# First raw-semaphore version of the DLRM tower: one-hot and gathered embedding lookup, grouped pairwise interaction, and a three-layer top network

A Trainium2 kernel in raw Bass, reviewed for correctness before it was run.

## The reference

~~~python
import numpy as np
import jax
import jax.numpy as jnp
def _softmax(x, axis=-1):
    return jax.nn.softmax(x, axis=axis)
def _gelu(x):
    return jax.nn.gelu(x, approximate=True)
def _silu(x):
    return jax.nn.silu(x)
def _sigmoid(x):
    return jax.nn.sigmoid(x)
def _layernorm(x, axis=-1, eps=1e-05):
    m = jnp.mean(x, axis=axis, keepdims=True)
    v = jnp.var(x, axis=axis, keepdims=True)
    return (x - m) / jnp.sqrt(v + eps)
def _scatter_add(tgt, idx, src, axis=0):
    return tgt.at[idx].add(src)
def _segment_sum(src, seg, n):
    return jax.ops.segment_sum(src, seg, n)
kernel_name = 'mk_dlrm_tower_d1_rec_r8_acc687'
def setup_inputs(seed: int=0):
    np.random.seed(seed)
    _w = jnp.asarray
    def _rec_inputs():
        import jax
        import jax.numpy as jnp
        _tk = jax.random.key(seed)
        ids = jnp.stack([jax.random.randint(jax.random.fold_in(_tk, 200 + f), (512,), 0, v, jnp.int32) for f, v in enumerate([1000, 1250, 1000, 12500, 1000, 1250, 125000, 1250, 1250, 1000, 1250, 1250, 1250, 12500, 1000, 1000, 1000, 1250, 1000, 12500, 1250, 1250, 12500, 1250, 1250, 1000])], axis=1)
        tbl_0 = 0.05 * jax.random.normal(jax.random.fold_in(_tk, 500 + 0), (1000, 128), jnp.float32)
        tbl_1 = 0.05 * jax.random.normal(jax.random.fold_in(_tk, 500 + 1), (1250, 128), jnp.float32)
        tbl_2 = 0.05 * jax.random.normal(jax.random.fold_in(_tk, 500 + 2), (1000, 128), jnp.float32)
        tbl_3 = 0.05 * jax.random.normal(jax.random.fold_in(_tk, 500 + 3), (12500, 128), jnp.float32)
        tbl_4 = 0.05 * jax.random.normal(jax.random.fold_in(_tk, 500 + 4), (1000, 128), jnp.float32)
        tbl_5 = 0.05 * jax.random.normal(jax.random.fold_in(_tk, 500 + 5), (1250, 128), jnp.float32)
        tbl_6 = 0.05 * jax.random.normal(jax.random.fold_in(_tk, 500 + 6), (125000, 128), jnp.float32)
        tbl_7 = 0.05 * jax.random.normal(jax.random.fold_in(_tk, 500 + 7), (1250, 128), jnp.float32)
        tbl_8 = 0.05 * jax.random.normal(jax.random.fold_in(_tk, 500 + 8), (1250, 128), jnp.float32)
        tbl_9 = 0.05 * jax.random.normal(jax.random.fold_in(_tk, 500 + 9), (1000, 128), jnp.float32)
        tbl_10 = 0.05 * jax.random.normal(jax.random.fold_in(_tk, 500 + 10), (1250, 128), jnp.float32)
        tbl_11 = 0.05 * jax.random.normal(jax.random.fold_in(_tk, 500 + 11), (1250, 128), jnp.float32)
        tbl_12 = 0.05 * jax.random.normal(jax.random.fold_in(_tk, 500 + 12), (1250, 128), jnp.float32)
        tbl_13 = 0.05 * jax.random.normal(jax.random.fold_in(_tk, 500 + 13), (12500, 128), jnp.float32)
        tbl_14 = 0.05 * jax.random.normal(jax.random.fold_in(_tk, 500 + 14), (1000, 128), jnp.float32)
        tbl_15 = 0.05 * jax.random.normal(jax.random.fold_in(_tk, 500 + 15), (1000, 128), jnp.float32)
        tbl_16 = 0.05 * jax.random.normal(jax.random.fold_in(_tk, 500 + 16), (1000, 128), jnp.float32)
        tbl_17 = 0.05 * jax.random.normal(jax.random.fold_in(_tk, 500 + 17), (1250, 128), jnp.float32)
        tbl_18 = 0.05 * jax.random.normal(jax.random.fold_in(_tk, 500 + 18), (1000, 128), jnp.float32)
        tbl_19 = 0.05 * jax.random.normal(jax.random.fold_in(_tk, 500 + 19), (12500, 128), jnp.float32)
        tbl_20 = 0.05 * jax.random.normal(jax.random.fold_in(_tk, 500 + 20), (1250, 128), jnp.float32)
        tbl_21 = 0.05 * jax.random.normal(jax.random.fold_in(_tk, 500 + 21), (1250, 128), jnp.float32)
        tbl_22 = 0.05 * jax.random.normal(jax.random.fold_in(_tk, 500 + 22), (12500, 128), jnp.float32)
        tbl_23 = 0.05 * jax.random.normal(jax.random.fold_in(_tk, 500 + 23), (1250, 128), jnp.float32)
        tbl_24 = 0.05 * jax.random.normal(jax.random.fold_in(_tk, 500 + 24), (1250, 128), jnp.float32)
        tbl_25 = 0.05 * jax.random.normal(jax.random.fold_in(_tk, 500 + 25), (1000, 128), jnp.float32)
        _rk = jax.random.fold_in(_tk, 7)
        r_dense_x = -0.000514642 + 1.00011 * jax.random.normal(jax.random.fold_in(_rk, 101), (512, 128), jnp.float32)
        W_top1 = 0.0456912 * jax.random.normal(jax.random.fold_in(_tk, 801), (479, 512), jnp.float32)
        W_top2 = 0.0441942 * jax.random.normal(jax.random.fold_in(_tk, 802), (512, 256), jnp.float32)
        W_top3 = 0.0625 * jax.random.normal(jax.random.fold_in(_tk, 803), (256, 1), jnp.float32)
        b_top1 = jnp.zeros((512,), jnp.float32)
        b_top2 = jnp.zeros((256,), jnp.float32)
        return (r_dense_x, ids, tbl_0, tbl_1, tbl_2, tbl_3, tbl_4, tbl_5, tbl_6, tbl_7, tbl_8, tbl_9, tbl_10, tbl_11, tbl_12, tbl_13, tbl_14, tbl_15, tbl_16, tbl_17, tbl_18, tbl_19, tbl_20, tbl_21, tbl_22, tbl_23, tbl_24, tbl_25, W_top1, b_top1, W_top2, b_top2, W_top3)
    r_dense_x, ids, tbl_0, tbl_1, tbl_2, tbl_3, tbl_4, tbl_5, tbl_6, tbl_7, tbl_8, tbl_9, tbl_10, tbl_11, tbl_12, tbl_13, tbl_14, tbl_15, tbl_16, tbl_17, tbl_18, tbl_19, tbl_20, tbl_21, tbl_22, tbl_23, tbl_24, tbl_25, W_top1, b_top1, W_top2, b_top2, W_top3 = _rec_inputs()
    def _L0_rec_setup():
        import jax, jax.numpy as jnp
        import numpy as np
        F = 26
        D = 128
        B = 2048
        _TRIU_I, _TRIU_J = np.triu_indices(F + 1, k=1)
        _TRIU_I = jnp.asarray(_TRIU_I)
        _TRIU_J = jnp.asarray(_TRIU_J)
        key = jax.random.key(seed)
        k1, k2 = jax.random.split(key)
        sparse_x = jax.random.normal(k1, (B, F, D), dtype=jnp.float32)
        dense_x = jax.random.normal(k2, (B, D), dtype=jnp.float32)
        return {'sparse_x': sparse_x, 'dense_x': dense_x}
    _L0_rec_all = _L0_rec_setup()
    _L0_rec_in = {k: v for k, v in _L0_rec_all.items() if k in ()}
    del _L0_rec_all
    return {'r_dense_x': r_dense_x, 'ids': ids, 'tbl_0': tbl_0, 'tbl_1': tbl_1, 'tbl_2': tbl_2, 'tbl_3': tbl_3, 'tbl_4': tbl_4, 'tbl_5': tbl_5, 'tbl_6': tbl_6, 'tbl_7': tbl_7, 'tbl_8': tbl_8, 'tbl_9': tbl_9, 'tbl_10': tbl_10, 'tbl_11': tbl_11, 'tbl_12': tbl_12, 'tbl_13': tbl_13, 'tbl_14': tbl_14, 'tbl_15': tbl_15, 'tbl_16': tbl_16, 'tbl_17': tbl_17, 'tbl_18': tbl_18, 'tbl_19': tbl_19, 'tbl_20': tbl_20, 'tbl_21': tbl_21, 'tbl_22': tbl_22, 'tbl_23': tbl_23, 'tbl_24': tbl_24, 'tbl_25': tbl_25, 'W_top1': W_top1, 'b_top1': b_top1, 'W_top2': W_top2, 'b_top2': b_top2, 'W_top3': W_top3}
def reference(r_dense_x, ids, tbl_0, tbl_1, tbl_2, tbl_3, tbl_4, tbl_5, tbl_6, tbl_7, tbl_8, tbl_9, tbl_10, tbl_11, tbl_12, tbl_13, tbl_14, tbl_15, tbl_16, tbl_17, tbl_18, tbl_19, tbl_20, tbl_21, tbl_22, tbl_23, tbl_24, tbl_25, W_top1, b_top1, W_top2, b_top2, W_top3):
    import jax
    import jax.numpy as jnp
    def _L0_rec_ref(sparse_x, dense_x):
        import jax, jax.numpy as jnp
        import numpy as np
        F = 26
        D = 128
        B = 2048
        _TRIU_I, _TRIU_J = np.triu_indices(F + 1, k=1)
        _TRIU_I = jnp.asarray(_TRIU_I)
        _TRIU_J = jnp.asarray(_TRIU_J)
        combined = jnp.concatenate([sparse_x, dense_x[:, None, :]], axis=1)
        interact = jnp.einsum('bfd,bgd->bfg', combined, combined)
        return interact[:, _TRIU_I, _TRIU_J]
    e = jnp.stack([tbl_0[ids[:, 0]], tbl_1[ids[:, 1]], tbl_2[ids[:, 2]], tbl_3[ids[:, 3]], tbl_4[ids[:, 4]], tbl_5[ids[:, 5]], tbl_6[ids[:, 6]], tbl_7[ids[:, 7]], tbl_8[ids[:, 8]], tbl_9[ids[:, 9]], tbl_10[ids[:, 10]], tbl_11[ids[:, 11]], tbl_12[ids[:, 12]], tbl_13[ids[:, 13]], tbl_14[ids[:, 14]], tbl_15[ids[:, 15]], tbl_16[ids[:, 16]], tbl_17[ids[:, 17]], tbl_18[ids[:, 18]], tbl_19[ids[:, 19]], tbl_20[ids[:, 20]], tbl_21[ids[:, 21]], tbl_22[ids[:, 22]], tbl_23[ids[:, 23]], tbl_24[ids[:, 24]], tbl_25[ids[:, 25]]], axis=1)
    z = _L0_rec_ref(e, r_dense_x)
    z = z.reshape(z.shape[0], -1)
    h = jnp.concatenate([z, r_dense_x], axis=1)
    h = jnp.maximum(h @ W_top1 + b_top1, 0.0)
    h = jnp.maximum(h @ W_top2 + b_top2, 0.0)
    y = h @ W_top3
    return y
_drawn_inputs = setup_inputs
def setup_inputs(seed=0):
    import zlib
    import numpy as np
    out = dict(_drawn_inputs(seed))
    spreads = {'b_top1': (0.0, 0.1), 'b_top2': (0.0, 0.1)}
    factors = {}
    for name, (base, spread) in spreads.items():
        noise = np.random.default_rng([zlib.crc32(name.encode()), seed]).standard_normal(out[name].shape)
        drawn = base * np.exp(spread * noise) if base else spread * noise
        out[name] = jnp.asarray(drawn.astype(out[name].dtype))
    for name, factor in factors.items():
        out[name] = (out[name] * factor).astype(out[name].dtype)
    return out
~~~

## The kernel

A first version; none has passed the check yet.

The kernel looks up ten small tables with one-hot fp32r matmuls on a high/low split, and fetches the other sixteen by indirect DMA followed by PE transposes. Both paths fill `vecs`, laid out as dimension by batch by slot. Interactions are computed four batch items per matmul, and the diagonal blocks are kept. A 32×32 VectorE transpose, a packing step and a PE transpose then turn them into columns for the first layer. The work of neighbouring batch tiles is pipelined over the five engines with hand-placed semaphores.

~~~python
from contextlib import ExitStack
import concourse.bass as bass
from concourse import mybir
from concourse.alu_op_type import AluOpType as ALU
F32 = mybir.dt.float32
F32R = mybir.dt.float32r
I32 = mybir.dt.int32
ACT = mybir.ActivationFunctionType
P = 128
BATCH, DIM = 512, 128
FEATS = 26
SLOTS = FEATS + 1
HID1, HID2 = 512, 256
PAIRS = SLOTS * (SLOTS - 1) // 2
ROWS = [1000, 1250, 1000, 12500, 1000, 1250, 125000, 1250, 1250, 1000, 1250, 1250, 1250,
        12500, 1000, 1000, 1000, 1250, 1000, 12500, 1250, 1250, 12500, 1250, 1250, 1000]
NUM_SELECTED = 10
SELECTED = sorted(range(FEATS), key=lambda f: (ROWS[f], f))[:NUM_SELECTED]
GATHERED = [f for f in range(FEATS) if f not in SELECTED]
FEATURE_OF = SELECTED + GATHERED + [FEATS]
TABLE_PARTS = 125
SPRAY = 112
MAX_CHUNKS = max(ROWS[f] for f in SELECTED) // TABLE_PARTS
TILES = BATCH // P
QUAD = 32
PER_GROUP = P // QUAD
GROUPS = P // PER_GROUP
COLS = SLOTS - 1
BANK = 512
GROUPS_PER_BANK = 4
GROUPS_PER_SET = 8
SETS = GROUPS // GROUPS_PER_SET
PACK = 4
PACKS = -(-len(GATHERED) // PACK)
LOW = SLOTS // 2
RECT = LOW * (SLOTS - LOW)
PAIR_CHUNKS = [(k, min(P, PAIRS - k)) for k in range(0, PAIRS, P)]
K1 = len(PAIR_CHUNKS) + 1
M1, M2 = HID1 // P, HID2 // P
def pair_order():
    order = [(i, j) for j in range(LOW, SLOTS) for i in range(LOW)]
    for m in range(1, SLOTS - LOW):
        if m < LOW:
            order += [(i, m) for i in range(m)]
        order += [(LOW + i, LOW + m) for i in range(m)]
    return order
def first_layer_rows():
    rows = []
    for s, u in pair_order():
        i, j = sorted((FEATURE_OF[s], FEATURE_OF[u]))
        rows.append(i * SLOTS - i * (i + 1) // 2 + j - i - 1)
    return rows + list(range(PAIRS, PAIRS + DIM))
EARLY = [[], [], [0], [1], [], [2], [3], [], [4], [5, 6, 7]]
NUM_EARLY = sum(map(len, EARLY))
def dlrm_kernel(nc, x_t, ids, ids_t, tables, w1, w2, small, y):
    chunks = [ROWS[f] // TABLE_PARTS for f in SELECTED]
    onehots_before = [sum(chunks[:k]) for k in range(NUM_SELECTED + 1)]
    RAW, SPLIT, HOT = 3, 2, 12
    IDS = 3
    with ExitStack() as ctx:
        def sb(name, shape, dt=F32):
            return ctx.enter_context(nc.sbuf_tensor(name, shape, dt))
        def ps(name, shape):
            return ctx.enter_context(nc.psum_tensor(name, shape, F32))
        def sem(name):
            return ctx.enter_context(nc.semaphore(name))
        ident = sb("ident", [P, P])
        row_of = sb("row_of", [P, 2, MAX_CHUNKS])
        ids_sb = sb("ids_sb", [P, TILES, FEATS], I32)
        ids_row = sb("ids_row", [P, IDS, BATCH], I32)
        raw = sb("raw", [P, RAW, MAX_CHUNKS, DIM])
        high = sb("high", [P, SPLIT, MAX_CHUNKS, DIM], F32R)
        low = sb("low", [P, SPLIT, MAX_CHUNKS, DIM], F32R)
        hot = sb("hot", [P, HOT, BATCH], F32R)
        gathered = sb("gathered", [P, TILES, len(GATHERED), DIM])
        vecs = sb("vecs", [DIM, BATCH, QUAD])
        xt_sb = sb("xt_sb", [DIM, BATCH])
        inter = sb("inter", [P, 2, COLS, GROUPS])
        square_room = sb("square_room", [P, (COLS + LOW + 1) * QUAD])
        square = square_room[:, 0:COLS * QUAD].rearrange("p (j i) -> p j i", i=QUAD)
        packed = sb("packed", [P, 2, PAIRS])
        pairs_t = sb("pairs_t", [P, 2, len(PAIR_CHUNKS), P])
        h1 = sb("h1", [P, M1, P])
        h2 = sb("h2", [P, M2, P])
        w1_sb = sb("w1_sb", [P, K1, HID1])
        w2_sb = sb("w2_sb", [P, M1, HID2])
        small_sb = sb("small_sb", [P, M1 + 2 * M2])
        b1_sb, b2_sb, w3_sb = small_sb[:, 0:M1], small_sb[:, M1:M1 + M2], small_sb[:, M1 + M2:]
        y_sb = sb("y_sb", [1, BATCH])
        ps_embed = ps("ps_embed", [P, 2, BANK])
        ps_trans = ps("ps_trans", [P, 2, BANK])
        ps_inter = ps("ps_inter", [P, 2, 2, BANK])
        ps_h1 = ps_embed[:, 0, :].rearrange("p (m b) -> p m b", m=M1)
        ps_h2 = ps_embed[:, 1, 0:M2 * P].rearrange("p (m b) -> p m b", m=M2)
        ps_y = ps_embed[0:1, 1, M2 * P:M2 * P + P]
        ids_loaded = sem("ids_loaded")
        x_loaded = sem("x_loaded")
        weights_loaded = sem("weights_loaded")
        table_loaded = [sem(f"table_loaded{i}") for i in range(RAW)]
        ids_row_loaded = [sem(f"ids_row_loaded{i}") for i in range(IDS)]
        pack_gathered = [sem(f"pack_gathered{i}") for i in range(TILES * PACKS)]
        consts_ready = sem("consts_ready")
        pads_zeroed = sem("pads_zeroed")
        high_ready = sem("high_ready")
        low_ready = sem("low_ready")
        hot_ready = sem("hot_ready")
        hot_used = sem("hot_used")
        embed_ready = sem("embed_ready")
        embed_stored = sem("embed_stored")
        dense_stored = sem("dense_stored")
        trans_ready = sem("trans_ready")
        trans_stored = sem("trans_stored")
        inter_ready = sem("inter_ready")
        inter_stored_dve = sem("inter_stored_dve")
        inter_stored_act = sem("inter_stored_act")
        squared = sem("squared")
        pairs_packed = sem("pairs_packed")
        h1_ready = sem("h1_ready")
        h1_stored = sem("h1_stored")
        h2_ready = sem("h2_ready")
        h2_stored = sem("h2_stored")
        y_ready = sem("y_ready")
        y_copied = sem("y_copied")
        y_written = sem("y_written")
        block = ctx.enter_context(nc.Block())
        def pack_features(n):
            t, g = divmod(n, PACKS)
            return t, g * PACK, min((g + 1) * PACK, len(GATHERED))
        def late_packs(t):
            if t + 1 >= TILES:
                return []
            return [n for n in range((t + 1) * PACKS, (t + 2) * PACKS) if n >= NUM_EARLY]
        def first_packs():
            return [n for n in range(PACKS) if n >= NUM_EARLY]
        def inter_block(t, s, r):
            n = t * SETS + s
            q = slice(r * QUAD, (r + 1) * QUAD)
            out = inter[q, t % 2, :, s * GROUPS_PER_SET:(s + 1) * GROUPS_PER_SET].rearrange(
                "p j (a g) -> p a g j", a=2)
            src = ps_inter[q, n % 2, :, 0:GROUPS_PER_BANK * PER_GROUP * COLS].rearrange(
                "p a (g r j) -> p a g r j", g=GROUPS_PER_BANK, r=PER_GROUP)[:, :, :, r]
            return out, src
        @block.sync
        def _(sp):
            def load_table(k):
                f, c = SELECTED[k], chunks[k]
                if k >= RAW:
                    sp.wait_ge(low_ready, k - RAW + 1)
                src = tables[f].rearrange("(p c) d -> p c d", c=c)
                sp.dma_start(raw[0:SPRAY, k % RAW, 0:c], src[0:SPRAY]).then_inc(table_loaded[k % RAW], 16)
                sp.dma_start(raw[SPRAY:TABLE_PARTS, k % RAW, 0:c],
                             src[SPRAY:TABLE_PARTS]).then_inc(table_loaded[k % RAW], 16)
            def load_ids_row(k):
                if k >= IDS:
                    sp.wait_ge(hot_ready, onehots_before[k - IDS + 1])
                f = SELECTED[k]
                sp.dma_start(ids_row[:, k % IDS], ids_t[f:f + 1, :].broadcast_to([P, BATCH])
                             ).then_inc(ids_row_loaded[k % IDS], 16)
            sp.dma_start(ids_sb[:], ids.rearrange("(t p) f -> p t f", p=P)).then_inc(ids_loaded, 16)
            for k in range(2):
                load_ids_row(k)
                load_table(k)
            sp.dma_start(xt_sb[:], x_t).then_inc(x_loaded, 16)
            for k in range(2, 4):
                load_ids_row(k)
                load_table(k)
            for c, (k0, n) in enumerate(PAIR_CHUNKS):
                sp.dma_start(w1_sb[0:n, c], w1[k0:k0 + n]).then_inc(weights_loaded, 16)
            sp.dma_start(w1_sb[:, K1 - 1], w1[PAIRS:PAIRS + DIM]).then_inc(weights_loaded, 16)
            sp.dma_start(w2_sb[:], w2.rearrange("(c p) n -> p c n", p=P)).then_inc(weights_loaded, 16)
            sp.dma_start(small_sb[:], small).then_inc(weights_loaded, 16)
            for k in range(4, NUM_SELECTED):
                load_ids_row(k)
                load_table(k)
            sp.wait_ge(y_copied, TILES)
            sp.dma_start(y, y_sb[:]).then_inc(y_written, 16)
            sp.wait_ge(y_written, 16)
        WEIGHT_DMAS = len(PAIR_CHUNKS) + 3
        @block.gpsimd
        def _(pool):
            def gather(n):
                t, f0, f1 = pack_features(n)
                for f in range(f0, f1):
                    table = tables[GATHERED[f]]
                    nc.gpsimd.indirect_dma_start(
                        gathered[:, t, f], None, table,
                        bass.IndirectOffsetOnAxis(ids_sb[:, t, GATHERED[f]:GATHERED[f] + 1], 0),
                    ).then_inc(pack_gathered[n], 16)
            for kind, c in enumerate(sorted(set(chunks))):
                nc.gpsimd.iota(row_of[:, kind, 0:c], [[1, c]], base=0, channel_multiplier=c,
                               allow_small_or_imprecise_dtypes=True).then_inc(consts_ready, 1)
            nc.gpsimd.memset(ident[:], 1.0).then_inc(consts_ready, 1)
            pool.wait_ge(consts_ready, len(set(chunks)) + 1)
            nc.gpsimd.affine_select(ident[:], ident[:], pattern=[[-1, P]], compare_op=ALU.is_equal,
                                    fill=0.0, base=0, channel_multiplier=1).then_inc(consts_ready, 1)
            pool.wait_ge(ids_loaded, 16)
            for n in range(TILES * PACKS):
                gather(n)
        NUM_CONSTS = len(set(chunks)) + 2
        @block.tensor
        def _(pe):
            trans_uses = [0]
            def trans_bank():
                n = trans_uses[0]
                trans_uses[0] += 1
                if n >= 2:
                    pe.wait_ge(trans_stored, n - 1)
                return ps_trans[:, n % 2, :].rearrange("p (f b) -> p f b", b=P)
            def transpose_pack(n):
                t, f0, f1 = pack_features(n)
                pe.wait_ge(pack_gathered[n], 16 * (f1 - f0))
                bank = trans_bank()
                for f in range(f0, f1):
                    last = nc.tensor.transpose(bank[:, f - f0], gathered[:, t, f], ident[:])
                last.then_inc(trans_ready, 1)
            def select(k):
                if k >= 2:
                    pe.wait_ge(embed_stored, k - 1)
                pe.wait_ge(high_ready, k + 1)
                pe.wait_ge(low_ready, k + 1)
                for c in range(chunks[k]):
                    n = onehots_before[k] + c
                    pe.wait_ge(hot_ready, n + 1)
                    column = hot[0:TABLE_PARTS, n % HOT]
                    nc.tensor.matmul(ps_embed[:, k % 2], high[0:TABLE_PARTS, k % SPLIT, c], column,
                                     start=(c == 0), stop=False)
                    last = nc.tensor.matmul(ps_embed[:, k % 2], low[0:TABLE_PARTS, k % SPLIT, c], column,
                                            start=False, stop=(c == chunks[k] - 1))
                    last.then_inc(hot_used, 1)
            def interact(t, s):
                n = t * SETS + s
                if n >= 2:
                    pe.wait_ge(inter_stored_dve, n - 1)
                    pe.wait_ge(inter_stored_act, n - 1)
                for g in range(GROUPS_PER_SET):
                    b0 = t * P + (s * GROUPS_PER_SET + g) * PER_GROUP
                    bank, at = divmod(g, GROUPS_PER_BANK)
                    width = PER_GROUP * COLS
                    last = nc.tensor.matmul(
                        ps_inter[:, n % 2, bank, at * width:(at + 1) * width],
                        vecs[:, b0:b0 + PER_GROUP, :], vecs[:, b0:b0 + PER_GROUP, 1:SLOTS],
                        start=True, stop=True)
                last.then_inc(inter_ready, 1)
            def transpose_pairs(t):
                pe.wait_ge(pairs_packed, t + 1)
                bank = trans_bank()
                for c, (k0, n) in enumerate(PAIR_CHUNKS):
                    last = nc.tensor.transpose(bank[0:n, c], packed[:, t % 2, k0:k0 + n], ident[:])
                last.then_inc(trans_ready, 1)
                return trans_uses[0]
            def layer1(t, pairs_use):
                if t == 0:
                    pe.wait_ge(weights_loaded, 16 * WEIGHT_DMAS)
                    pe.wait_ge(embed_stored, NUM_SELECTED)
                else:
                    pe.wait_ge(h1_stored, t)
                pe.wait_ge(trans_stored, pairs_use)
                for m in range(M1):
                    cols = slice(m * P, (m + 1) * P)
                    for c, (k0, n) in enumerate(PAIR_CHUNKS):
                        nc.tensor.matmul(ps_h1[:, m], w1_sb[0:n, c, cols], pairs_t[0:n, t % 2, c],
                                         start=(c == 0), stop=False)
                    last = nc.tensor.matmul(ps_h1[:, m], w1_sb[:, K1 - 1, cols],
                                            xt_sb[:, t * P:(t + 1) * P], start=False, stop=True)
                last.then_inc(h1_ready, 1)
            def layer2(t):
                if t >= 1:
                    pe.wait_ge(h2_stored, t)
                    pe.wait_ge(y_copied, t)
                pe.wait_ge(h1_stored, t + 1)
                for m in range(M2):
                    for c in range(M1):
                        last = nc.tensor.matmul(ps_h2[:, m], w2_sb[:, c, m * P:(m + 1) * P], h1[:, c],
                                                start=(c == 0), stop=(c == M1 - 1))
                last.then_inc(h2_ready, 1)
            def layer3(t):
                pe.wait_ge(h2_stored, t + 1)
                for c in range(M2):
                    last = nc.tensor.matmul(ps_y, w3_sb[:, c:c + 1], h2[:, c],
                                            start=(c == 0), stop=(c == M2 - 1))
                last.then_inc(y_ready, 1)
            pe.wait_ge(consts_ready, NUM_CONSTS)
            for k in range(NUM_SELECTED):
                select(k)
                for n in EARLY[k]:
                    transpose_pack(n)
            for n in first_packs():
                transpose_pack(n)
            pe.wait_ge(pads_zeroed, 1)
            pe.wait_ge(dense_stored, 1)
            pe.wait_ge(embed_stored, NUM_SELECTED)
            pairs_use = {}
            uses_before_tile = {0: trans_uses[0]}
            for t in range(TILES):
                pe.wait_ge(trans_stored, uses_before_tile[t])
                late = late_packs(t)
                for s in range(SETS):
                    interact(t, s)
                    if t >= 1:
                        if s == 0 and t >= 2:
                            layer3(t - 2)
                        if s == 1:
                            pairs_use[t - 1] = transpose_pairs(t - 1)
                        if s == 2:
                            layer1(t - 1, pairs_use[t - 1])
                        if s == 3:
                            layer2(t - 1)
                    for n in late[s::SETS]:
                        transpose_pack(n)
                uses_before_tile[t + 1] = trans_uses[0]
            layer3(TILES - 2)
            last_tile = TILES - 1
            pairs_use[last_tile] = transpose_pairs(last_tile)
            layer1(last_tile, pairs_use[last_tile])
            layer2(last_tile)
            layer3(last_tile)
        @block.scalar
        def _(act):
            trans_uses = [0]
            def split_high(k):
                act.wait_ge(table_loaded[k % RAW], 32 * (k // RAW + 1))
                if k >= SPLIT:
                    act.wait_ge(hot_used, onehots_before[k - SPLIT + 1])
                nc.scalar.activation(high[0:TABLE_PARTS, k % SPLIT, 0:chunks[k]],
                                     raw[0:TABLE_PARTS, k % RAW, 0:chunks[k]],
                                     ACT.Copy).then_inc(high_ready, 1)
            def store_embed(k):
                act.wait_ge(hot_used, onehots_before[k + 1])
                nc.scalar.activation(vecs[:, :, k], ps_embed[:, k % 2], ACT.Copy).then_inc(embed_stored, 1)
            def store_pack(n):
                t, f0, f1 = pack_features(n)
                u = trans_uses[0]
                trans_uses[0] += 1
                act.wait_ge(trans_ready, u + 1)
                slot = NUM_SELECTED + f0
                out = vecs[:, t * P:(t + 1) * P, slot:slot + f1 - f0].rearrange("d b f -> d f b")
                bank = ps_trans[:, u % 2, 0:(f1 - f0) * P].rearrange("p (f b) -> p f b", b=P)
                nc.scalar.activation(out, bank, ACT.Copy).then_inc(trans_stored, 1)
            def store_pairs(t):
                u = trans_uses[0]
                trans_uses[0] += 1
                act.wait_ge(trans_ready, u + 1)
                if t >= 2:
                    act.wait_ge(h1_ready, t - 1)
                bank = ps_trans[:, u % 2, :].rearrange("p (f b) -> p f b", b=P)
                full = len(PAIR_CHUNKS) - 1
                rest = PAIR_CHUNKS[-1][1]
                nc.scalar.activation(pairs_t[:, t % 2, 0:full], bank[:, 0:full], ACT.Copy)
                nc.scalar.activation(pairs_t[0:rest, t % 2, full], bank[0:rest, full],
                                     ACT.Copy).then_inc(trans_stored, 1)
            def store_inter(t, s):
                n = t * SETS + s
                act.wait_ge(inter_ready, n + 1)
                if s == 0 and t >= 2:
                    act.wait_ge(squared, t - 1)
                for r in (2, 3):
                    last = nc.scalar.activation(*inter_block(t, s, r), ACT.Copy)
                last.then_inc(inter_stored_act, 1)
            def store_y(t):
                act.wait_ge(y_ready, t + 1)
                nc.scalar.activation(y_sb[:, t * P:(t + 1) * P], ps_y, ACT.Copy).then_inc(y_copied, 1)
            split_high(0)
            for k in range(NUM_SELECTED):
                if k + 1 < NUM_SELECTED:
                    split_high(k + 1)
                if k == 0:
                    act.wait_ge(x_loaded, 16)
                    nc.scalar.activation(vecs[:, :, SLOTS - 1], xt_sb[:], ACT.Copy).then_inc(dense_stored, 1)
                store_embed(k)
                for n in EARLY[k]:
                    store_pack(n)
            for n in first_packs():
                store_pack(n)
            for t in range(TILES):
                late = late_packs(t)
                for s in range(SETS):
                    store_inter(t, s)
                    if t >= 1:
                        if s == 0 and t >= 2:
                            store_y(t - 2)
                        if s == 1:
                            store_pairs(t - 1)
                    for n in late[s::SETS]:
                        store_pack(n)
            store_y(TILES - 2)
            store_pairs(TILES - 1)
            store_y(TILES - 1)
        @block.vector
        def _(dve):
            def split_low(k):
                dve.wait_ge(high_ready, k + 1)
                nc.vector.tensor_sub(low[0:TABLE_PARTS, k % SPLIT, 0:chunks[k]],
                                     raw[0:TABLE_PARTS, k % RAW, 0:chunks[k]],
                                     high[0:TABLE_PARTS, k % SPLIT, 0:chunks[k]].bitcast(F32)
                                     ).then_inc(low_ready, 1)
            def make_hot(k):
                kind = sorted(set(chunks)).index(chunks[k])
                dve.wait_ge(ids_row_loaded[k % IDS], 16 * (k // IDS + 1))
                for c in range(chunks[k]):
                    n = onehots_before[k] + c
                    if n >= HOT:
                        dve.wait_ge(hot_used, n - HOT + 1)
                    nc.vector.tensor_scalar(hot[0:TABLE_PARTS, n % HOT], ids_row[0:TABLE_PARTS, k % IDS],
                                            row_of[0:TABLE_PARTS, kind, c:c + 1], None,
                                            ALU.is_equal).then_inc(hot_ready, 1)
            def store_inter(t, s):
                n = t * SETS + s
                dve.wait_ge(inter_ready, n + 1)
                for r in (0, 1):
                    last = nc.vector.tensor_copy(*inter_block(t, s, r))
                last.then_inc(inter_stored_dve, 1)
            def pack_pairs(t):
                dve.wait_ge(inter_stored_dve, SETS * (t + 1))
                dve.wait_ge(inter_stored_act, SETS * (t + 1))
                nc.vector.transpose(square, inter[:, t % 2]).then_inc(squared, 1)
                dve.wait_ge(squared, t + 1)
                out = packed[:, t % 2]
                last = nc.vector.tensor_copy(out[:, 0:RECT].rearrange("p (j i) -> p j i", i=LOW),
                                             square[:, LOW - 1:COLS, 0:LOW])
                at = RECT
                flat = square_room[:, :]
                step = LOW * QUAD + LOW
                for m in range(1, SLOTS - LOW):
                    first = (m - 1) * QUAD
                    if m < LOW:
                        out2 = out[:, at:at + 2 * m].rearrange("p (two i) -> p two i", two=2)
                        src2 = flat[:, first:first + 2 * step].rearrange("p (two x) -> p two x", two=2)
                        last = nc.vector.tensor_copy(out2, src2[:, :, 0:m])
                        at += 2 * m
                    else:
                        last = nc.vector.tensor_copy(out[:, at:at + m], flat[:, first + step:first + step + m])
                        at += m
                last.then_inc(pairs_packed, 1)
            def relu1(t):
                dve.wait_ge(h1_ready, t + 1)
                if t >= 1:
                    dve.wait_ge(h2_ready, t)
                for m in range(M1):
                    last = nc.vector.tensor_scalar(h1[:, m], ps_h1[:, m], b1_sb[:, m:m + 1], 0.0,
                                                   ALU.add, ALU.max)
                last.then_inc(h1_stored, 1)
            def relu2(t):
                dve.wait_ge(h2_ready, t + 1)
                if t >= 1:
                    dve.wait_ge(y_ready, t)
                for m in range(M2):
                    last = nc.vector.tensor_scalar(h2[:, m], ps_h2[:, m], b2_sb[:, m:m + 1], 0.0,
                                                   ALU.add, ALU.max)
                last.then_inc(h2_stored, 1)
            dve.wait_ge(consts_ready, NUM_CONSTS)
            nc.vector.memset(vecs[:, :, SLOTS:QUAD], 0.0).then_inc(pads_zeroed, 1)
            for k in range(NUM_SELECTED):
                split_low(k)
                make_hot(k)
            dve.wait_ge(weights_loaded, 16 * WEIGHT_DMAS)
            for t in range(TILES):
                for s in range(SETS):
                    store_inter(t, s)
                    if t >= 1 and s == 0 and t >= 2:
                        relu2(t - 2)
                    if t >= 1 and s == 3:
                        relu1(t - 1)
                pack_pairs(t)
            relu2(TILES - 2)
            relu1(TILES - 1)
            relu2(TILES - 1)
def kernel(**inputs):
    import numpy as np
    import concourse.bacc as bacc
    from concourse.bass_utils import run_bass_kernel_spmd as run
    a = {k: np.asarray(v) for k, v in inputs.items()}
    arrays = {
        "x_t": np.ascontiguousarray(a["r_dense_x"].T),
        "ids": np.ascontiguousarray(a["ids"]),
        "ids_t": np.ascontiguousarray(a["ids"].T),
        "w1": np.ascontiguousarray(a["W_top1"][first_layer_rows()]),
        "w2": np.ascontiguousarray(a["W_top2"]),
        "small": np.ascontiguousarray(np.concatenate(
            [a["b_top1"].reshape(M1, P).T, a["b_top2"].reshape(M2, P).T, a["W_top3"].reshape(M2, P).T], axis=1)),
    }
    for f in range(FEATS):
        arrays[f"table{f}"] = np.ascontiguousarray(a[f"tbl_{f}"])
    nc = bacc.Bacc("TRN2", target_bir_lowering=False, num_devices=1)
    dram = {name: nc.dram_tensor(name, v.shape, mybir.dt.from_np(v.dtype), kind="ExternalInput").ap()
            for name, v in arrays.items()}
    y = nc.dram_tensor("y", (1, BATCH), F32, kind="ExternalOutput").ap()
    dlrm_kernel(nc, dram["x_t"], dram["ids"], dram["ids_t"], [dram[f"table{f}"] for f in range(FEATS)],
                dram["w1"], dram["w2"], dram["small"], y)
    return run(nc, [arrays], core_ids=[0]).results[0]["y"].reshape(BATCH, 1)
~~~

## The check

The check is the build for the chip, then a run in the instruction-level simulator with its race detector on. The run must end, and the outputs must be finite and agree with the reference within bounds. The ways it can end:

A. it passes
B. a data race: two accesses to the same memory (SBUF, PSUM or DRAM) that nothing orders, a PSUM bank conflict among them
C. a semaphore race: a wait that different increments can meet, or an increment or clear that is not ordered with a wait and can change what the wait sees
D. deadlock or hang: instructions wait on each other for ever, whether the build finds the cycle, the simulator stops, or the run times out
E. NaN or inf turns up in an output or on the way
F. wrong values: finite, but they differ from the reference by more than the check allows
G. a read of memory that was never written or still holds another tile's data, or an access out of bounds
H. the build refuses the kernel: no space, an operand or instruction that the hardware rules do not allow, or a check of the builder such as low-precision accumulation
I. the chip stops the program with an error

## The review, before the run

**Space.** SBUF comes to about 203,000 bytes per partition, under the roughly 208 KiB usable. PSUM is 2 + 2 + 4 = 8 banks. Both fit.

**Lookup pipeline.**
- `chunks` is nine 8s and one 10, so there are 82 one-hots.
- `raw` is reloaded after `low_ready >= k - RAW + 1`. `split_low` itself waits for `high_ready`, so both readers are done.
- `high` is rewritten after `hot_used >= onehots_before[k - SPLIT + 1]`. `low` inherits that order through `high_ready`.
- The `hot` ring of 12 waits for `hot_used >= n - HOT + 1`.
- Each `table_loaded` semaphore gets 32 per round from two DMAs, and only the full 32 is awaited. `weights_loaded` gets 6×16, which matches `WEIGHT_DMAS`.
- `consts_ready` reaches 4 = `NUM_CONSTS`.
- SP, ACT, DVE and PE each wait only on earlier work, so no cycle was found.

**Transpose banks.** PE and ACT use `ps_trans` in the same order: eight early packs, then in tiles 1 and 2 one pairs transpose and one pack per set, then the last two pairs transposes. Use n waits for `trans_stored >= n - 1`, which is correct for two banks. `uses_before_tile` is 8, 8, 13, 18, so each tile's packs are stored before its `interact`.

**Interaction buffers.** `ps_inter` waits for both store semaphores at n - 1. DVE and ACT read the same bank at once, but on partitions 0–63 and 64–127. The Trainium skill's PSUM page says different quadrants of one bank do not collide. For `inter`, ACT waits on `squared >= t - 1`, and DVE is ordered by its own wait on `squared` in `pack_pairs`. `packed` reuse is ordered through `h1_ready`.

**Top layers.** `ps_h2` and `ps_y` share a bank. `layer2` waits for `h2_stored` and `y_copied`, and `layer3` waits for `h2_stored`, so no engine overlaps there. `h1`, `h2` and `pairs_t` each have a reader-done wait.

**Initialisation and packing.** All 32 slots of `vecs` are written before `interact`. The packing yields 182 + 156 + 13 = 351 entries and matches `pair_order()`. The longest slice ends at 1210 of 1280, and only written elements are copied. The triangular row formula is right.

**Least trusted place: batch order through the interaction.** `b0 = t * P + (s * GROUPS_PER_SET + g) * PER_GROUP` with `vecs[:, b0:b0 + PER_GROUP, :]` puts four consecutive items in one matmul. For group G and r = 0..3 the item is b = 4G + r, and its rows are partitions 32r + i. `inter_block` stores this as `inter[32r + i, j, G]`.

`nc.vector.transpose(square, inter[:, t % 2])` works on independent 32×32 blocks, as the skill's VectorE page states. It therefore gives `square[32r + G, j, i]`, so item 4G + r sits on partition 32r + G. Item 1 is on partition 32, item 2 on 64 and item 4 on 1.

Nothing restores the order:
- `pack_pairs` stays within partitions.
- `transpose_pairs` uses a plain identity.
- `store_pairs` copies `bank[:, 0:full]` straight into `pairs_t`.
- `layer1` accumulates `pairs_t[0:n, t % 2, c]` with `xt_sb[:, t * P:(t + 1) * P]`, which is in natural order.
- The host passes `r_dense_x.T` unpermuted and only reshapes `y`.

Column 32 of a tile therefore adds the pairs of item 1 to the dense features of item 32. Only the few items with 4G + r = 32r + G are right.

The size is not negligible. The 26 dense-sparse products have standard deviation 0.05·√128 ≈ 0.57, so the pairs add about 8.6 of variance before weights, against 128 for the dense input. Swapping them for another item's pairs disturbs the pre-activation by about √(17/137) ≈ 35 %. The values stay finite. None of the waits is affected, so neither a race nor a stall should appear first.

**Numerics otherwise.** The high/low split keeps the one-hot lookups close to fp32, and the other matmuls are fp32.

A 3 %, B 4 %, C 1 %, D 2 %, E 1 %, F 84 %, G 1 %, H 3 %, I 1 %

Forecast: F

## The result

The version gave wrong values.

~~~text
output 0 (512, 1): relative error 4.888e-01 (under 2e-2 is asked for); farthest at (464, 0): 0.6857898831367493 for 0.3700447082519531
~~~

## The repair

A later version passed the same check. Against the failing version:

~~~diff
--- before.py
+++ after.py
@@ -73,7 +73,7 @@
         low = sb("low", [P, SPLIT, MAX_CHUNKS, DIM], F32R)
         hot = sb("hot", [P, HOT, BATCH], F32R)
         gathered = sb("gathered", [P, TILES, len(GATHERED), DIM])
-        vecs = sb("vecs", [DIM, BATCH, QUAD])
+        vecs = sb("vecs", [DIM, TILES, GROUPS, PER_GROUP, QUAD])
         xt_sb = sb("xt_sb", [DIM, BATCH])
         inter = sb("inter", [P, 2, COLS, GROUPS])
         square_room = sb("square_room", [P, (COLS + LOW + 1) * QUAD])
@@ -132,6 +132,10 @@
             return [n for n in range((t + 1) * PACKS, (t + 2) * PACKS) if n >= NUM_EARLY]
         def first_packs():
             return [n for n in range(PACKS) if n >= NUM_EARLY]
+        def slot_of_all(s):
+            return vecs[:, :, :, :, s].rearrange("d t g r -> d t r g")
+        def by_group(columns):
+            return columns.rearrange("p (t r g) -> p t r g", t=TILES, g=GROUPS)
         def inter_block(t, s, r):
             n = t * SETS + s
             q = slice(r * QUAD, (r + 1) * QUAD)
@@ -233,12 +237,12 @@
                     pe.wait_ge(inter_stored_dve, n - 1)
                     pe.wait_ge(inter_stored_act, n - 1)
                 for g in range(GROUPS_PER_SET):
-                    b0 = t * P + (s * GROUPS_PER_SET + g) * PER_GROUP
+                    group = vecs[:, t, s * GROUPS_PER_SET + g]
                     bank, at = divmod(g, GROUPS_PER_BANK)
                     width = PER_GROUP * COLS
                     last = nc.tensor.matmul(
                         ps_inter[:, n % 2, bank, at * width:(at + 1) * width],
-                        vecs[:, b0:b0 + PER_GROUP, :], vecs[:, b0:b0 + PER_GROUP, 1:SLOTS],
+                        group, group[:, :, 1:SLOTS],
                         start=True, stop=True)
                 last.then_inc(inter_ready, 1)
             def transpose_pairs(t):
@@ -326,15 +330,15 @@
                                      ACT.Copy).then_inc(high_ready, 1)
             def store_embed(k):
                 act.wait_ge(hot_used, onehots_before[k + 1])
-                nc.scalar.activation(vecs[:, :, k], ps_embed[:, k % 2], ACT.Copy).then_inc(embed_stored, 1)
+                nc.scalar.activation(slot_of_all(k), by_group(ps_embed[:, k % 2]), ACT.Copy).then_inc(embed_stored, 1)
             def store_pack(n):
                 t, f0, f1 = pack_features(n)
                 u = trans_uses[0]
                 trans_uses[0] += 1
                 act.wait_ge(trans_ready, u + 1)
                 slot = NUM_SELECTED + f0
-                out = vecs[:, t * P:(t + 1) * P, slot:slot + f1 - f0].rearrange("d b f -> d f b")
-                bank = ps_trans[:, u % 2, 0:(f1 - f0) * P].rearrange("p (f b) -> p f b", b=P)
+                out = vecs[:, t, :, :, slot:slot + f1 - f0].rearrange("d g r f -> d f r g")
+                bank = ps_trans[:, u % 2, 0:(f1 - f0) * P].rearrange("p (f r g) -> p f r g", f=f1 - f0, g=GROUPS)
                 nc.scalar.activation(out, bank, ACT.Copy).then_inc(trans_stored, 1)
             def store_pairs(t):
                 u = trans_uses[0]
@@ -365,7 +369,7 @@
                     split_high(k + 1)
                 if k == 0:
                     act.wait_ge(x_loaded, 16)
-                    nc.scalar.activation(vecs[:, :, SLOTS - 1], xt_sb[:], ACT.Copy).then_inc(dense_stored, 1)
+                    nc.scalar.activation(slot_of_all(SLOTS - 1), by_group(xt_sb[:]), ACT.Copy).then_inc(dense_stored, 1)
                 store_embed(k)
                 for n in EARLY[k]:
                     store_pack(n)
@@ -448,7 +452,7 @@
                                                    ALU.add, ALU.max)
                 last.then_inc(h2_stored, 1)
             dve.wait_ge(consts_ready, NUM_CONSTS)
-            nc.vector.memset(vecs[:, :, SLOTS:QUAD], 0.0).then_inc(pads_zeroed, 1)
+            nc.vector.memset(vecs[:].rearrange("d t g r s -> d (t g r) s")[:, :, SLOTS:QUAD], 0.0).then_inc(pads_zeroed, 1)
             for k in range(NUM_SELECTED):
                 split_low(k)
                 make_hot(k)
~~~

## Which parts matter

Each of these was run through the same check:

- only the part of the repair at lines 76 to 76 (from `vecs = sb("vecs", [DIM, BATCH, QUAD])`) of the failing version: was refused by the build ("AssertionError: matmul output partition dimension mismatch: expected 16384 (lhsT free dimension), but got 128 /   line 487, in kernel: dlrm_kernel(nc, dram["x_t"], dram["ids"], dram["ids_t"], [dram[f"table{f}"] for f in range(FEATS)], /   line 200, in dlrm_kernel: @block.tensor")
- only the part of the repair at lines 236 to 241 (from `b0 = t * P + (s * GROUPS_PER_SET + g) * PER_GROUP`) of the failing version: was refused by the build ("IndexError: too many indices for AP: access pattern is 1-dimensional, but 3 were indexed /   line 487, in kernel: dlrm_kernel(nc, dram["x_t"], dram["ids"], dram["ids_t"], [dram[f"table{f}"] for f in range(FEATS)], /   line 200, in dlrm_kernel: @block.tensor")
- only the part of the repair at lines 336 to 337 (from `out = vecs[:, t * P:(t + 1) * P, slot:slot + f1 - f0].rearrange("d b f`) of the failing version: was refused by the build ("IndexError: too many indices for AP: access pattern is 3-dimensional, but 5 were indexed /   line 487, in kernel: dlrm_kernel(nc, dram["x_t"], dram["ids"], dram["ids_t"], [dram[f"table{f}"] for f in range(FEATS)], /   line 317, in dlrm_kernel: @block.scalar")
- the repair without its part at lines 76 to 76 (from `vecs = sb("vecs", [DIM, BATCH, QUAD])`) of the failing version: was refused by the build ("IndexError: too many indices for AP: access pattern is 1-dimensional, but 3 were indexed /   line 491, in kernel: dlrm_kernel(nc, dram["x_t"], dram["ids"], dram["ids_t"], [dram[f"table{f}"] for f in range(FEATS)], /   line 204, in dlrm_kernel: @block.tensor")
- the repair without its part at lines 236 to 241 (from `b0 = t * P + (s * GROUPS_PER_SET + g) * PER_GROUP`) of the failing version: was refused by the build ("AssertionError: matmul output partition dimension mismatch: expected 16384 (lhsT free dimension), but got 128 /   line 491, in kernel: dlrm_kernel(nc, dram["x_t"], dram["ids"], dram["ids_t"], [dram[f"table{f}"] for f in range(FEATS)], /   line 204, in dlrm_kernel: @block.tensor")
- the repair without its part at lines 329 to 329 (from `nc.scalar.activation(vecs[:, :, k], ps_embed[:, k % 2], ACT.Copy).then`) of the failing version: failed with a data race ("RaceCondition: Single-core race (core 0) / WRITE(vecs) without proper synchronization with prior op WRITE(vecs) which is Activation instruction #3, but this WRITE is only synchronized with Activation instructions through #1. / Prior Instruction I-995 : ACT Activation wait:S[x_loaded]>=16 out=[dt.float32@vecs_set+26:[[16384, 128], [4096, 4], [32, 4], [128, 32]]] in=[dt.float32@xt_sb_set:[[512, 128], [1, 512]], 0, 1, 0] func=ActivationFunctionType.Copy  update:S[dense_stored]++1")

## Why

The fault is a batch permutation between the interaction and the first layer. It has no single bad line. `interact` groups the items one way, and the 32×32 transpose in `pack_pairs` lays them out another way.

**The lines**
- `b0 = t * P + (s * GROUPS_PER_SET + g) * PER_GROUP` with `vecs[:, b0:b0 + PER_GROUP, :]` puts four consecutive items in one matmul. With G the group number (0..31) and r = 0..3, the item is 4G + r. Its diagonal block lies on partitions 32r + i.
- `inter_block` stores that block as `inter[32r + i, j, G]`.
- `nc.vector.transpose(square, inter[:, t % 2])` swaps i and G inside each 32-partition block. This is the 32×32-block behaviour that the Trainium skill's page "VectorE: DVE Perf Modes" states. Item 4G + r ends on partition 32r + G.
- The copies in `pack_pairs` after that transpose stay within partitions. `transpose_pairs` uses the plain `ident`, and `store_pairs` copies straight through.
- `layer1` then accumulates these columns with `xt_sb[:, t * P:(t + 1) * P]`, which is in natural order.

**The arithmetic**
- 4G + r = 32r + G means 3G = 31r. With G ≤ 31 this holds only for (0, 0) and (31, 3), which are items 0 and 127 of a tile. So 8 of 512 items keep their own pairs.
- The tool's farthest element is 464. That is tile 3, local column 80 = 32·2 + 16, so r = 2 and G = 16.
- Its pairs come from local item 4·16 + 2 = 66, which is row 450. Output 464 therefore combined the dense features of row 464 with the interactions of row 450.
- Every number is finite and every wait is met, so only the comparison, 4.888e-01 against 2e-2, objects.

**The repair**
It declares `vecs` as `[DIM, TILES, GROUPS, PER_GROUP, QUAD]`. `by_group` reads columns as `(t r g)`, `slot_of_all` writes them to `[t, g, r]`, and `store_pack` does the same with `(f r g)`. Group g now holds local items g, 32 + g, 64 + g and 96 + g. After the transpose, item 32r + g sits on partition 32r + g, its natural place. This cures the fault. The tolerance and the waits are unchanged.

The hunks are one change of layout, and none of the partial repairs that were run passes:
- The new declaration alone, or the repair without the `interact` hunk, is refused with "expected 16384". The old slice `b0:b0 + PER_GROUP` at b0 = 0 now spans all four tiles, 4·32·4·32.
- The `interact` hunk alone, or the repair without the new declaration, fails with "access pattern is 1-dimensional, but 3 were indexed". The `store_pack` hunk alone fails with "3-dimensional, but 5 were indexed".
- Without the `store_embed` hunk, `vecs[:, :, k]` selects group k with all its slots. That write also covers slot 26, which the dense store (`vecs_set+26`) had written. The resulting race belongs to that mixture and is not a second fault of the failing version.

The `memset` hunk only follows the new layout. The old expression would zero groups 27..31 in place of the pad slots (not run).

**Not settled**
No run isolates the new item order from the new storage layout. A second host copy of `x_t`, permuted to the transposed order and read by `layer1` alone, with `y` put back in order on the host, could also cure the fault (not run). Permuting the one `x_t` would not do, because the dense slot of `vecs` is filled from the same `xt_sb`.

## On a chip

The harm would be the same on a chip: finite, repeatable wrong outputs for 504 of 512 items, with no error raised by this fault. This rests on the index arithmetic of the code and on the skill's statement that VectorE transposes independent 32×32 blocks; no chip run is shown.

## The review in hindsight

The review was right in both the letter and the cause. The deciding step was following one item's index through every stage: "It therefore gives `square[32r + G, j, i]`, so item 4G + r sits on partition 32r + G."

It then looked for a line that might restore the order. It went through `pack_pairs`, `transpose_pairs`, `store_pairs`, `layer1` and the host arrays, and found none. The repair changes that order, together with the layout of `vecs`, and nothing in the synchronisation, which agrees with the claim that "None of the waits is affected".

One step was left loose. "Only the few items with 4G + r = 32r + G are right" could have been solved: it gives items 0 and 127 of each tile. The 35 % estimate is for the first layer's pre-activation, so it should not be read as a prediction of the reported 4.888e-01 on the output. It was reason enough to expect an error above 2e-2.

## What to carry to other kernels

Where a kernel packs several batch items into one matmul and later redistributes them with a blockwise transpose, write the item number as a formula in the group and the place within it, and carry it through every stage. Check that formula wherever the result meets data in natural order, such as another operand of the same accumulation or the output. A permutation like this one gives finite values and satisfies every semaphore, so in a run it is the comparison with the reference that shows it. When the layout of a buffer changes, change every index into it: the partial repairs here were refused by the build or turned into a data race.
